# A change to a kernel

A Trainium2 kernel in raw Bass. Each change is traced through the code before it is run; then its result is given, and at the end why.

## The inputs

From the reference program:

~~~python
kernel_name = 'mk_seq_postln_d1_jaxref_r4_1a40e1'
_drawn_inputs = setup_inputs
def setup_inputs(seed: int=0):
    np.random.seed(seed)
    _w = jnp.asarray
    def _L0_attn_setup():
        import jax, jax.numpy as jnp
        import numpy as np
        import math
        B, N, E, D = (4, 2048, 256, 64)
        key = jax.random.key(seed)
        kx, kq, kk, kv, ko = jax.random.split(key, 5)
        x = jax.random.normal(kx, (B, N, E), dtype=jnp.float32)
        wq = jnp.sign(jax.random.normal(kq, (D, E), dtype=jnp.float32)) / math.sqrt(E)
        wk = jnp.sign(jax.random.normal(kk, (D, E), dtype=jnp.float32)) / math.sqrt(E)
        wv = jnp.sign(jax.random.normal(kv, (D, E), dtype=jnp.float32)) / math.sqrt(E)
        wo = jnp.sign(jax.random.normal(ko, (E, D), dtype=jnp.float32)) / math.sqrt(D)
        return {'x': x, 'wq': wq, 'wk': wk, 'wv': wv, 'wo': wo}
    _L0_attn_in = _L0_attn_setup()
    def _L0_ffn_setup():
        import jax, jax.numpy as jnp
        import numpy as np
        D_IN, D_HID = (256, 1024)
        def _ternary(key, shape):
            return jax.random.randint(key, shape, -1, 2).astype(jnp.float32)
        def _tlin(x, w, s):
            return jnp.einsum('bsi,oi->bso', x, w) * s
        key = jax.random.key(seed)
        ks = jax.random.split(key, 12)
        inv = lambda fan: 1.0 / np.sqrt(fan).astype(np.float32)
        return {'x': jax.random.normal(ks[0], (4, 512, D_IN), dtype=jnp.float32), 'w1_w': _ternary(ks[1], (D_HID, D_IN)), 'w1_s': jax.random.uniform(ks[2], (D_HID,), dtype=jnp.float32) * inv(D_IN), 'w2_w': _ternary(ks[3], (D_HID, D_IN)), 'w2_s': jax.random.uniform(ks[4], (D_HID,), dtype=jnp.float32) * inv(D_IN), 'h1_w': _ternary(ks[5], (D_HID, D_HID)), 'h1_s': jax.random.uniform(ks[6], (D_HID,), dtype=jnp.float32) * inv(D_HID), 'h2_w': _ternary(ks[7], (D_HID, D_HID)), 'h2_s': jax.random.uniform(ks[8], (D_HID,), dtype=jnp.float32) * inv(D_HID), 'w3_w': _ternary(ks[9], (D_IN, D_HID)), 'w3_s': jax.random.uniform(ks[10], (D_IN,), dtype=jnp.float32) * inv(D_HID)}
    _L0_ffn_in = _L0_ffn_setup()
    _d = {'L0_attn_x': _L0_attn_in['x'], 'L0_attn_wq': _L0_attn_in['wq'], 'L0_attn_wk': _L0_attn_in['wk'], 'L0_attn_wv': _L0_attn_in['wv'], 'L0_attn_wo': _L0_attn_in['wo'], 'L0_ffn_w1_w': _L0_ffn_in['w1_w'], 'L0_ffn_w1_s': _L0_ffn_in['w1_s'], 'L0_ffn_w2_w': _L0_ffn_in['w2_w'], 'L0_ffn_w2_s': _L0_ffn_in['w2_s'], 'L0_ffn_h1_w': _L0_ffn_in['h1_w'], 'L0_ffn_h1_s': _L0_ffn_in['h1_s'], 'L0_ffn_h2_w': _L0_ffn_in['h2_w'], 'L0_ffn_h2_s': _L0_ffn_in['h2_s'], 'L0_ffn_w3_w': _L0_ffn_in['w3_w'], 'L0_ffn_w3_s': _L0_ffn_in['w3_s']}
    _x0 = _d['L0_attn_x']
    _d['L0_attn_x'] = jax.random.normal(jax.random.fold_in(jax.random.key(seed), 1), (1, 4096, 256), dtype=_x0.dtype)
    del _x0
    return _d
def setup_inputs(seed=0):
    import zlib
    import numpy as np
    out = dict(_drawn_inputs(seed))
    spreads = {}
    factors = {'L0_ffn_w1_w': 8.0,
     'L0_ffn_w1_s': 8.0,
     'L0_ffn_w2_w': 8.0,
     'L0_ffn_w2_s': 8.0,
     'L0_ffn_h1_w': 8.0,
     'L0_ffn_h1_s': 8.0,
     'L0_ffn_h2_w': 8.0,
     'L0_ffn_h2_s': 8.0,
     'L0_ffn_w3_w': 8.0,
     'L0_ffn_w3_s': 8.0}
    for name, (base, spread) in spreads.items():
        noise = np.random.default_rng([zlib.crc32(name.encode()), seed]).standard_normal(out[name].shape)
        drawn = base * np.exp(spread * noise) if base else spread * noise
        out[name] = jnp.asarray(drawn.astype(out[name].dtype))
    for name, factor in factors.items():
        out[name] = (out[name] * factor).astype(out[name].dtype)
    return out
~~~

## The kernel

This version passes the check below. Parts that the changes do not touch are left out, as marked.

~~~python
import math
import concourse.bass as bass
from concourse import mybir
from contextlib import ExitStack
P = 128
TOK, E, D, HID = 4096, 256, 64, 1024
BLK = 512
NB = TOK // BLK
NP = NB // 2
TPB = BLK // P
EC = E // P
HC = HID // P
HALF = HID // 2
KH = HC // 2
EPS = 1e-5
CTX_SCALE = math.sqrt(3.0 / D)
NCST = 4
WCH = 1024
W1_AT, W2_AT = 0, EC * HID
FRONT = [*range(2, NB), 0, 1]
NPROD = 7
USES = 18
# ... lines 23 to 31 stand in the diff
WARM_START, WARM_TR, WARM_L1 = 7, 3, 4
TR1_AFTER = 5
def quarters(p):
    return (0, 1, 2, 3, 4, 5) if p % 2 == 0 else (1, 0, 3, 2, 5, 4)
def homes(p, l):
    a, b, c, d, e, f = quarters(p)
    return (a, b, c, d, e, f) if l == 0 else (f, e, b, a, c, d)
def slot_of(p, u):
    return (u - 2 if p == NP - 1 and u >= 16 else u) % SLOTS
def operand_home(p, u):
    if u < 2 * NPROD:
        x11, x21, x12, x22, t2, _ = homes(p, u // NPROD)
        return (x11, x21, t2, x11, x21, x12, x22)[u % NPROD]
    x11, x21, _, _, t2, c11 = homes(p, 1)
    return (c11, t2, x11, x21)[u - 2 * NPROD]
def build(nc, xT_in, xr_in, wkv_src, wq_in, wo_in, w1_in, w2_in, h1_in, h2_in, w3_src, sc_in, s3_in, out):
    f32, f32r, i32, u16 = mybir.dt.float32, mybir.dt.float32r, mybir.dt.int32, mybir.dt.uint16
    ALU, ACT, AX = mybir.AluOpType, mybir.ActivationFunctionType, mybir.AxisListType
    ctx = ExitStack()
    with ctx:
# ... lines 52 to 63 left out
        w12 = sb("w12", [P, 2 * EC * HID], f32r)
        w3_at = top[0]
        w3 = sb("w3", [P, HC, E], f32r)
# ... lines 67 to 72 left out
        R = [sb(f"R{i}", [P, 2, KH, BLK], f32r) for i in range(SLOTS)]
# ... lines 74 to 105 left out
        unit = [over(f"unit{i}", unit_at[i], [P, 4, HALF]) for i in range(NU)]
        beside = [over(f"beside{i}", beside_at[i], [P, HALF]) for i in range(NU)]
        scaled = U[:, 1, 2:4, :].rearrange("p a n -> p (a n)").rearrange("p (t e) -> p t e", e=E)
        ps = ctx.enter_context(nc.psum_tensor("ps", [P, 8, BLK], f32))
# ... lines 110 to 119 left out
        unit_in = [sem(f"unit_in{i}") for i in range(NU)]
        unit_out = [sem(f"unit_out{i}") for i in range(NU)]
# ... lines 122 to 124 left out
        combo_step, combos_made, bits_done = sem("combo_step"), sem("combos_made"), sem("bits_done")
        flagsum, fsum_done, flag_done = sem("flagsum"), sem("fsum_done"), sem("flag_done")
# ... lines 127 to 129 left out
        q_ready, qhi_done, qlo_done = sem("q_ready"), sem("qhi_done"), sem("qlo_done")
# ... lines 131 to 134 left out
        prod, cp_done, add_done, gelu_done = sem("prod"), sem("cp_done"), sem("add_done"), sem("gelu_done")
        w3a, w3c, w3b, w3_used = sem("w3a"), sem("w3c"), sem("w3b"), sem("w3_used")
        sum_done = [sem(f"sum_done{i}") for i in range(2)]
# ... lines 138 to 141 left out
        norm_done = [sem(f"norm_done{i}") for i in range(2)]
# ... lines 143 to 164 left out
        def n_gelu(L, i, j):
            return 16 * L + 4 * i + j + 1
# ... lines 167 to 187 left out
        def _(sp):
# ... lines 189 to 196 left out
            def load_w12(i):
                at = i * EC * HID
                sp.wait_ge(w12_relayed[i], 16)
                sp.dma_start(w12[:, at:at + EC * HID].bitcast(f32), w12_dram[:, at:at + EC * HID]).then_inc(w12_in[i], 16)
# ... lines 201 to 204 left out
            def load_unit(i):
                if i >= 6:
                    sp.wait_ge(l1_tile, 2 * HC * (i - 5))
                src = sources[i // KH].rearrange("p (h i n) -> p h i n", h=2, i=KH)[:, :, i % KH, :]
                sp.dma_start(unit[i][:, :, :].rearrange("p (h a) n -> p h (a n)", h=2), src).then_inc(unit_in[i], 16)
            def store_unit(i):
                sp.wait_ge(combos_made, i + 1)
                sp.dma_start(combos[:, i // KH, 0:4, i % KH, :], unit[i][:, :, :]).then_inc(unit_out[i], 16)
                sp.dma_start(combos[:, i // KH, 4, i % KH, :], beside[i][:, :]).then_inc(unit_out[i], 16)
# ... lines 214 to 223 left out
            def store_block(b):
                sp.wait_ge(norm_done[1], b + 1)
# ... lines 226 to 234 left out
            load_unit(0)
            sp.wait_ge(kv_ready, 1)
            load_x(FRONT[4], 0)
            sp.wait_ge(kv_ready, 2)
            load_x(FRONT[5], 1)
            load_unit(1)
            sp.wait_ge(kv_ready, 3)
            load_x(FRONT[6], 2)
            sp.wait_ge(kv_ready, 4)
            load_x(FRONT[7], 3)
            relay_w12(0)
            relay_w12(1)
            sp.wait_ge(kv_ready, 5)
            load_rows(0)
            load_unit(2)
            load_w12(0)
            sp.wait_ge(kv_ready, 6)
            load_rows(1)
            load_w12(1)
# ... lines 254 to 272 stand in the diff
            for p in range(NP):
                g = 2 * NPROD * p
                load_ring(g + 3)
                if p > 0:
                    store_block(2 * p - 2)
                load_ring(g + 4)
                if p > 0:
                    store_block(2 * p - 1)
                    if p < NP - 1:
                        sp.wait_ge(stored[0], 16 * p)
                        load_x(2 * p + 2, (2 * p + 2) % 4)
                load_ring(g + 5)
# ... lines 285 to 299 stand in the diff
                        sp.wait_ge(unit_out[5], UNIT_STORED)
                        sp.wait_ge(bits_done, n_bits("sums", 5))
                        sp.dma_start(w3[:, :, :].rearrange("p k e -> p (k e)").bitcast(f32), w3_dram).then_inc(w3_in, 16)
            store_block(NB - 2)
            for q in range(TPB):
                sp.wait_ge(tile_norm[1], q + 1)
                at = (NB - 1) * TPB * E + q * E
                sp.dma_start(out[:, at:at + E], xr[:, 3, q * E:(q + 1) * E]).then_inc(stored[1], 16)
            sp.wait_ge(stored[0], NP * 16)
            sp.wait_ge(stored[1], (NP - 1 + TPB) * 16)
        @block.gpsimd
        def _(pool):
            nc.gpsimd.memset(ident[:, :], 0.0).then_inc(made, 1)
            pool.wait_ge(made, 1)
            nc.gpsimd.affine_select(out=ident[:, :], in_=ident[:, :], compare_op=ALU.not_equal, fill=1.0, base=0,
                                    pattern=[[-1, P]], channel_multiplier=1).then_inc(made, 1)
            nc.gpsimd.memset(ones[:, :], 1.0).then_inc(made, 1)
            nc.gpsimd.memset(nhalf[:, :], -0.5).then_inc(made, 1)
# ... lines 318 to 320 left out
            def combine(i):
                w11, w21, w12_, w22 = (unit[i][:, a, :] for a in range(4))
                pool.wait_ge(unit_in[i], 16)
                pool.wait_ge(bits_done, n_bits("whole", i))
                if i in (4, 5):
                    pool.wait_ge(op_ready, 2)
                if i >= 6:
                    pool.wait_ge(h_made, 2 * HC)
                nc.gpsimd.tensor_tensor(beside[i][:, :], w11, w21, ALU.subtract).then_inc(combo_step, 1)
                pool.wait_ge(combo_step, 3 * i + 1)
                nc.gpsimd.tensor_tensor(w21, w21, w22, ALU.add).then_inc(combo_step, 1)
                pool.wait_ge(combo_step, 3 * i + 2)
                nc.gpsimd.tensor_tensor(w11, w21, w11, ALU.subtract).then_inc(combo_step, 1)
                pool.wait_ge(combo_step, 3 * i + 3)
                nc.gpsimd.tensor_tensor(w12_, w12_, w11, ALU.subtract).then_inc(combos_made, 1)
            def inverse_deviation(ln, n):
                k = (n - ln) % 2
                pool.wait_ge(aggr_done[ln], n)
                nc.gpsimd.tensor_tensor(ve[ln][:, k, :], mv[ln][:, k, :, 1], eps[:, :], ALU.add).then_inc(ve_done[ln], 1)
                pool.wait_ge(ve_done[ln], n)
                nc.gpsimd.tensor_tensor(rstd[ln][:, k, :], ve[ln][:, k, :], nhalf[:, :], ALU.pow).then_inc(rstd_done[ln], 1)
            def inverse_deviation_tilewise(ln):
                for q in range(TPB):
                    pool.wait_ge(tile_aggr[ln], q + 1)
                    nc.gpsimd.tensor_tensor(ve[ln][:, ln, q:q + 1], mv[ln][:, ln, q, 1:2], eps[:, 0:1], ALU.add).then_inc(tile_ve[ln], 1)
                    pool.wait_ge(tile_ve[ln], q + 1)
                    nc.gpsimd.tensor_tensor(rstd[ln][:, ln, q:q + 1], ve[ln][:, ln, q:q + 1], nhalf[:, 0:1], ALU.pow).then_inc(tile_rstd[ln], 1)
            def quarter_made(p, l, which, c):
                if l == 0:
                    pool.wait_ge(h_made, HC * (2 * p + which // 2) + KH * (which % 2) + c + 1)
                else:
                    pool.wait_ge(gelu_done, n_gelu(2 * p, (0, 1, 3, 2)[which], c))
            def differences(p, l):
                L = 2 * p + l
                x11, _, x12, x22, t2 = (quarter[i] for i in homes(p, l)[:5])
                for c in range(KH):
# ... lines 357 to 360 left out
                    pool.wait_ge(t_done, n_t(L, 2 * c))
                    if l == 1:
                        pool.wait_ge(lo_done, n_split(p, 5, c))
                    elif p > 0:
                        pool.wait_ge(lo_done, n_split(p - 1, 16, c))
                    else:
                        pool.wait_ge(unit_out[0], UNIT_STORED)
                        pool.wait_ge(bits_done, n_bits("sums", 0))
                    nc.gpsimd.tensor_tensor(t2[:, c, :], x22[:, c, :], x12[:, c, :], ALU.subtract).then_inc(t_done, 1)
            def further_differences(p, l):
                L, u0 = 2 * p + l, NPROD * l
                x11, x21, _, _, t2 = (quarter[i] for i in homes(p, l)[:5])
                for c in range(KH):
                    pool.wait_ge(lo_done, n_split(p, u0, c))
                    pool.wait_ge(t_done, n_t(L, 2 * c + 1))
                    nc.gpsimd.tensor_tensor(x11[:, c, :], t2[:, c, :], x11[:, c, :], ALU.subtract).then_inc(t_done, 1)
                for c in range(KH):
# ... lines 378 to 398 stand in the diff
                    inverse_deviation(0, 2 * p + 3)
                further_differences(p, 1)
                inverse_deviation(1, 2 * p + 1)
            inverse_deviation_tilewise(1)
        @block.scalar
        def _(act):
            taken = [0]
            def bits(src, s, col):
                if taken[0]:
                    act.wait_ge(bits_done, taken[0])
                taken[0] += 1
                nc.scalar.activation(junk[:, 0:src.shape[1]], src, ACT.Copy, accum_out=lowf[:, s, col:col + 1]).then_inc(bits_done, 1)
            def bits_of_w12(i):
                act.wait_ge(w12_in[i // EC], 16)
                bits(low_halves(w12[:, i * WCH:(i + 1) * WCH]), 0, i)
            def bits_of_whole(i):
                act.wait_ge(unit_in[i], 16)
                bits(low_halves(unit[i][:, :, :].rearrange("p a n -> p (a n)")), 1 + i // KH, 3 * (i % KH))
            def bits_of_sums(i):
                act.wait_ge(combos_made, i + 1)
                bits(low_halves(unit[i][:, 0:3, :].rearrange("p a n -> p (a n)")), 1 + i // KH, 3 * (i % KH) + 1)
                bits(low_halves(beside[i][:, :]), 1 + i // KH, 3 * (i % KH) + 2)
            def bits_of_w3(h):
                act.wait_ge(w3_in, 16)
                bits(low_halves(w3[:, h * KH:(h + 1) * KH, :].rearrange("p k e -> p (k e)")), 3, h)
            def hi_of_q(b, bank):
                act.wait_ge(q_ready, b + 1)
                if b >= 2:
                    act.wait_ge(op_ready, b - 1)
                if b in (2, 3):
                    act.wait_ge(unit_out[b + 2], UNIT_STORED)
                nc.scalar.copy(qs[b % 2][:, :], ps[:, bank, :]).then_inc(qhi_done, 1)
            def hi_of_transposed(b, bank):
                act.wait_ge(tr_ready, b + 1)
                if b in (2, 3):
                    act.wait_ge(unit_out[b + 4], UNIT_STORED)
                for c in range(EC):
                    nc.scalar.copy(x1T[b % 2][:, 0, c, :], ps[:, bank + c, :]).then_inc(trhi_done, 1)
            def silu(beta, j, base):
                act.wait_ge(l1_tile, 2 * HC * beta + 2 * j + 1)
                if beta > 0 or j >= 2:
                    act.wait_ge(h_made, HC * beta + j - 1)
                if beta == 2 and j == 0:
                    act.wait_ge(unit_out[6], UNIT_STORED)
                    act.wait_ge(unit_out[7], UNIT_STORED)
                nc.scalar.activation(sg[:, j % 2, :], ps[:, base + (2 * j) % 4, :], ACT.Silu, scale=sc[:, 0, j:j + 1]).then_inc(silu_done, 1)
            def slot_free(p, u):
                if p == NP - 1 and u >= 16:
                    act.wait_ge(w3a, NP)
                    return
                p, u = (p, u - SLOTS) if u >= SLOTS else (p - 1, u + USES - SLOTS)
# ... lines 450 to 461 left out
            def hi(p, u, c):
                L, n = 2 * p + u // NPROD, u % NPROD
                if u >= 2 * NPROD:
                    act.wait_ge(gelu_done, n_gelu(2 * p + 1, u - 2 * NPROD, c))
# ... lines 466 to 470 left out
                else:
                    act.wait_ge(gelu_done, n_gelu(2 * p, {0: 0, 1: 1, 6: 2}[n], c))
                slot_free(p, u)
                nc.scalar.copy(R[slot_of(p, u)][:, 0, c, :], quarter[operand_home(p, u)][:, c, :]).then_inc(hi_done, 1)
            def copy_out(L, i, j):
                act.wait_ge(prod, n_prod(L, (0, 2, 3)[i], j))
                if i == 1:
                    act.wait_ge(gelu_done, n_gelu(L, 0, j))
                elif L > 0:
                    act.wait_ge(gelu_done, n_gelu(L - 1, 3 if i == 0 else 2, j))
# ... lines 481 to 484 left out
                if i == 2 and L % 2 == 0 and L > 0:
                    act.wait_ge(sum_done[1], L)
                nc.scalar.copy(U[:, 1 if i == 2 else 0, j, :], ps[:, B + j, :]).then_inc(cp_done, 1)
            def gelu(p, l, i, j):
# ... lines 489 to 501 left out
                elif i == 1:
                    act.wait_ge(prod, n_prod(L, 4, j))
                    src, dst = ps[:, B + j, :], t2
                    act.wait_ge(lo_done, n_split(p, u0 + 2, j))
                    act.wait_ge(t_done, n_t(L, 15))
                elif i == 2:
                    act.wait_ge(add_done, n_add(L, 1, j))
                    src, dst = U[:, 1, j, :], x11
                    act.wait_ge(lo_done, n_split(p, u0 + 3, j))
                else:
                    act.wait_ge(add_done, n_add(L, 2, j))
                    src, dst = U[:, 0, j, :], x21
                    act.wait_ge(lo_done, n_split(p, u0 + 4, j))
                nc.scalar.activation(quarter[dst][:, j, :], src, ACT.Gelu, scale=sc[:, 2 + l, chunk:chunk + 1]).then_inc(gelu_done, 1)
            def hidden(p, l):
                L, u0 = 2 * p + l, NPROD * l
                more = p < NP - 1
                for j in range(KH):
# ... lines 520 to 541 stand in the diff
                            hi_of_q(2 * p + 2 + i, A + i)
                        else:
                            hi_of_transposed(2 * p + 2 + i, A + 2 * i)
                for j in range(KH):
# ... lines 546 to 558 stand in the diff
                    for c in range(KH):
                        hi(p, u0 + 9, c)
                for j in range(KH):
                    gelu(p, l, 3, j)
                    if l == 0:
                        hi(p, u0 + 8, j)
                    elif not more:
                        hi(p, u0 + 10, j)
            act.wait_ge(made, 6)
            nc.scalar.activation(rstd[1][:, 0, 0:1], ones[:, :], ACT.Silu)
            bits_of_whole(0)
            bits_of_sums(0)
            bits_of_whole(1)
# ... lines 572 to 600 stand in the diff
                if p < NP - 1:
                    beta = 2 * p + 2
                    for j in range(HC):
                        silu(beta, j, B)
                        hi(p, 15 + j // KH, j % KH)
                    for j in range(HC):
                        silu(beta + 1, j, B)
                        if j < KH:
                            hi(p, 17, j)
                        else:
                            hi(p + 1, 0, j - KH)
                    for c in range(KH):
                        hi(p + 1, 1, c)
        @block.vector
        def _(dve):
            def flag_out(s):
                dve.wait_ge(flagsum, s + 1)
                nc.vector.tensor_reduce(fsum[:, s:s + 1], flag_at(s), AX.X, ALU.max).then_inc(fsum_done, 1)
                dve.wait_ge(fsum_done, s + 1)
                nc.vector.tensor_scalar(flag[:, s:s + 1], fsum[:, s:s + 1], 0.0, None, ALU.is_gt).then_inc(flag_done, 1)
# ... lines 621 to 630 left out
            def residual1(b, bank):
                dve.wait_ge(op_ready, b + 1)
                dve.wait_ge(xf_in[b % 4], xf_rows(b))
                nc.vector.tensor_tensor(xr[:, b % 4, :], ps[:, bank:bank + 2, :].rearrange("p a n -> p (a n)"),
                                        xr[:, b % 4, :], ALU.add).then_inc(sum_done[0], 1)
            def residual2(b):
                if b % 2 == 0:
                    dve.wait_ge(w3a, b // 2 + 1)
                else:
                    dve.wait_ge(w3b, b // 2 + 1)
                nc.vector.tensor_tensor(scaled, rows_of(b), s3b[:, :].unsqueeze(1).broadcast_to([P, TPB, E]),
                                        ALU.mult).then_inc(w3_used, 1)
                dve.wait_ge(w3_used, b + 1)
                nc.vector.tensor_tensor(xr[:, b % 4, :], scaled.rearrange("p t e -> p (t e)"), xr[:, b % 4, :],
                                        ALU.add).then_inc(sum_done[1], 1)
            def stats(ln, b, n):
                y = xr[:, b % 4, :].rearrange("p (t e) -> p t e", e=E)
                dve.wait_ge(sum_done[ln], n)
                if n > 2:
                    dve.wait_ge(norm_done[ln], n - 2)
                elif b == 2:
                    dve.wait_ge(tile_norm[0], TPB)
                for q in range(TPB):
                    last = nc.vector.bn_stats(st[ln][:, b % 2, q, :], y[:, q, :])
                last.then_inc(stats_done[ln], 1)
                dve.wait_ge(stats_done[ln], n)
# ... lines 657 to 670 stand in the diff
                dve.wait_ge(silu_done, HC * beta + j + 1)
                dve.wait_ge(l1_tile, 2 * HC * beta + 2 * j + 2)
                nc.vector.scalar_tensor_tensor(quarter[dst][:, j % KH, :], ps[:, base + (2 * j + 1) % 4, :], sc[:, 1, j:j + 1],
                                               sg[:, j % 2, :], ALU.mult, ALU.mult).then_inc(h_made, 1)
            def lo(p, u, c):
                r = R[slot_of(p, u)]
                if p == 0 and u < 2:
                    chunks = KH * u + c + 1
                    dve.wait_ge(h_made, chunks)
                    nc.vector.tensor_copy(r[:, 0, c, :], quarter[operand_home(p, u)][:, c, :]).then_inc(hi_early, 1)
                    dve.wait_ge(hi_early, chunks)
                else:
                    dve.wait_ge(hi_done, n_hi(p, u, c))
                nc.vector.tensor_tensor(r[:, 1, c, :], quarter[operand_home(p, u)][:, c, :], r[:, 0, c, :].bitcast(f32),
                                        ALU.subtract).then_inc(lo_done, 1)
            def add_first(L, j):
                dve.wait_ge(cp_done, n_copy(L, 0, j))
                dve.wait_ge(prod, n_prod(L, 1, j))
# ... lines 689 to 697 left out
            def hidden(p, l):
# ... lines 699 to 701 left out
                if l == 0 and p > 0:
                    residual2(2 * p - 1)
                    stats(1, 2 * p - 1, 2 * p)
# ... lines 705 to 711 left out
                if l == 0 and p > 0:
                    normalise(1, 2 * p - 1, 2 * p)
                if l == 1 and more:
                    normalise(0, a, a)
                for j in range(KH):
                    lo(p, u0 + 4, j)
                if l == 1 and more:
                    normalise(0, b, b)
                for j in range(KH):
                    lo(p, u0 + 5, j)
                if more:
                    for i in range(2):
                        if l == 0:
                            lo_of_q(a + i, A + i)
                        else:
                            lo_of_transposed(a + i, A + 2 * i)
                for j in range(KH):
                    lo(p, u0 + 6, j)
                for j in range(KH + 1):
                    if j < KH:
                        add_fourth(L, j)
                    if j > 0:
# ... lines 734 to 741 stand in the diff
                if l == 1 and not more:
                    for c in range(KH):
                        lo(p, u0 + 8, c)
# ... lines 745 to 750 stand in the diff
                        lo(p, u0 + 8, j - 1)
                    if j > 0 and l == 1 and not more:
                        lo(p, u0 + 10, j - 1)
                if l == 0 and more:
                    stats(0, a, a)
                    stats(0, b, b)
            nc.vector.memset(zeros[:, :], 0.0).then_inc(zeros_made, 1)
            for f in range(NB):
                dve.wait_ge(kv_ready, f + 1)
                if f >= 2:
                    dve.wait_ge(et_ready, f - 1)
                nc.vector.tensor_copy(kv[f % 2][:, :], ps[:, f % 2, :]).then_inc(kv_out, 1)
            dve.wait_ge(et_ready, NB)
            nc.vector.tensor_copy(ET[:, :, :], ps[0:D, 2, 0:D].unsqueeze(1).broadcast_to([D, 2, D])).then_inc(et_out, 1)
            dve.wait_ge(t1_ready, 1)
            nc.vector.tensor_scalar(T1[:, :], ps[:, 3, 0:E], CTX_SCALE, None, ALU.mult).then_inc(t1_out, 1)
            dve.wait_ge(t1_out, 1)
            nc.vector.tensor_copy(T1s[:, 0, :], T1[:, :]).then_inc(t1_split, 1)
# ... lines 769 to 771 left out
            def normalised_tilewise(ln, b, add, early):
                y = xr[:, b % 4, :].rearrange("p (t e) -> p t e", e=E)
                def normalise_tile(q):
                    dve.wait_ge(tile_rstd[ln], q + 1)
                    nc.vector.tensor_scalar(y[:, q, :], y[:, q, :], mv[ln][:, ln, q, 0:1], rstd[ln][:, ln, q:q + 1],
                                            ALU.subtract, ALU.mult).then_inc(tile_norm[ln], 1)
                for q in range(TPB):
                    add(q, y[:, q, :]).then_inc(tile_sum[ln], 1)
                    dve.wait_ge(tile_sum[ln], q + 1)
                    nc.vector.bn_stats(st[ln][:, ln, q, :], y[:, q, :]).then_inc(tile_stats[ln], 1)
                    dve.wait_ge(tile_stats[ln], q + 1)
                    nc.vector.bn_aggr(mv[ln][:, ln, q, :], st[ln][:, ln, q, :]).then_inc(tile_aggr[ln], 1)
                    if 1 <= q <= early:
                        normalise_tile(q - 1)
                    elif ln == 0:
                        lo_of_q(1, 7)
                for q in range(early, TPB):
                    normalise_tile(q)
            def attention_residual(q, y):
                dve.wait_ge(*((op_tile, q + 1) if q < TPB - 1 else (op_ready, 1)))
                return nc.vector.tensor_tensor(y, ps[:, q, 0:E], y, ALU.add)
            def down_residual(q, y):
                dve.wait_ge(w3b, NP - 1 + q + 1)
                nc.vector.tensor_tensor(scaled[:, q, :], tail_rows(q), s3b[:, :], ALU.mult).then_inc(tile_scaled, 1)
                dve.wait_ge(tile_scaled, q + 1)
                return nc.vector.tensor_tensor(y, scaled[:, q, :], y, ALU.add)
            dve.wait_ge(xf_in[0], xf_rows(0))
            normalised_tilewise(0, 0, attention_residual, TPB - 1)
            flag_out(0)
            lo_of_transposed(0, 6)
            residual1(1, 4)
            dve.wait_ge(cst_in, 16 * NCST)
            for j in range(HC):
# ... lines 805 to 811 stand in the diff
            for j in range(HC):
                gate(0, 1, j, A)
                lo(0, j // KH, j % KH)
                if j == 4:
                    flag_out(1)
            for p in range(NP):
                hidden(p, 0)
                hidden(p, 1)
                if p < NP - 1:
                    beta = 2 * p + 2
                    for j in range(HC):
# ... lines 823 to 838 stand in the diff
            stats(1, NB - 2, NB - 1)
            normalise(1, NB - 2, NB - 1)
            normalised_tilewise(1, NB - 1, down_residual, 1)
        @block.tensor
        def _(pe):
            def q_products(b, chunks, bank):
                xt = xr[:, (b + 2) % 4 if b < 2 else b % 4, :].rearrange("p (t c n) -> p t c n", c=EC, t=TPB)
                for c in chunks:
                    last = nc.tensor.matmul(ps[:, bank, :], wq[:, c, :], xt[:, :, c, :], start=c == 0, stop=c == EC - 1)
                    if c == EC - 1:
                        last.then_inc(q_ready, 1)
            def kv_products(f):
                if f == 0:
                    pe.wait_ge(x_first, 16)
                else:
                    pe.wait_ge(xf_in[f % 4], 16 * (f // 4 + 1))
                if f >= 2:
                    pe.wait_ge(kv_out, f - 1)
                xt = xr[:, f % 4, :].rearrange("p (t c n) -> p t c n", c=EC, t=TPB)
                for q in range(TPB):
                    if f == 0 and q == 1:
                        pe.wait_ge(xf_in[0], 16)
                    for c in range(EC):
                        last = nc.tensor.matmul(ps[:, f % 2, q * P:(q + 1) * P], xt[:, q, c, :], wkv[:, c, :],
                                                start=c == 0, stop=c == EC - 1)
                last.then_inc(kv_ready, 1)
            def energy(f):
                pe.wait_ge(kv_out, f + 1)
                for q in range(TPB):
                    k, v = kv[f % 2][:, q * P:q * P + D], kv[f % 2][:, q * P + D:(q + 1) * P]
                    last = nc.tensor.matmul(ps[0:D, 2, 0:D], v, k, start=(f == 0 and q == 0),
                                            stop=(f == NB - 1 and q == TPB - 1))
                last.then_inc(et_ready, 1)
# ... lines 872 to 874 left out
            def attention_out(b, to, tilewise=False):
                pe.wait_ge(qlo_done, b + 1)
                for q in range(TPB):
                    for part in range(2):
                        if tilewise and q == 0:
                            pe.wait_ge(t1_split, part + 1)
                        last = nc.tensor.matmul(to(q), qs[b % 2][:, q * P:(q + 1) * P], T1s[:, part, :],
                                                start=part == 0, stop=part == 1)
                    if tilewise and q < TPB - 1:
                        last.then_inc(op_tile, 1)
                last.then_inc(op_ready, 1)
            def transposes(b, bank, tilewise=False):
                if not tilewise:
                    pe.wait_ge(norm_done[0], b)
                y = xr[:, b % 4, :].rearrange("p (t e) -> p t e", e=E)
                for q in range(TPB):
                    if tilewise:
                        pe.wait_ge(tile_norm[0], q + 1)
                    for c in range(EC):
                        last = nc.tensor.transpose(ps[:, bank + c, q * P:(q + 1) * P], y[:, q, c * P:(c + 1) * P], ident[:, :])
                    if tilewise and q < TPB - 1:
                        keep_clock(WARM_TR, 0)
                last.then_inc(tr_ready, 1)
            def flag_sum(s):
                pe.wait_ge(bits_done, (n_bits("w12", 3), n_bits("sums", KH - 1), n_bits("sums", NU - 1), n_bits("w3", 1))[s])
                at = lowf[:, :, :].rearrange("p s c -> p (s c)") if s == 3 else lowf[:, s, :]
                nc.tensor.matmul(flag_at(s), ones[:, :], at, start=True, stop=True).then_inc(flagsum, 1)
# ... lines 902 to 910 left out
            def l1_free(beta, t):
# ... lines 912 to 917 left out
                elif beta > 0:
                    pe.wait_ge(gelu_done, n_gelu(2 * p - 1, 1, t))
            def l1(beta, base, view, side=None):
                for t in range(2 * HC):
                    j, at = t // 2, (W1_AT, W2_AT)[t % 2]
                    l1_free(beta, t)
                    for c in range(EC):
# ... lines 925 to 928 left out
                        w = view(w12[:, at + c * HID + j * P:at + c * HID + (j + 1) * P])
                        for part in range(2):
                            last = nc.tensor.matmul(ps[:, base + t % 4, :], w, view(x1T[beta % 2][:, part, c, :]),
                                                    start=c == 0 and part == 0, stop=c == EC - 1 and part == 1)
                    last.then_inc(l1_tile, 1)
                    if side is not None:
                        side(t)
            def bank_free(p, l, n, j):
                L = 2 * p + l
                if n == 0 and l == 0:
                    if j == 0:
                        pe.wait_ge(h_made, 2 * HC * (p + 1))
                        if p == 0:
                            pe.wait_ge(sum_done[0], 1)
                            pe.wait_ge(trlo_done, 2 * EC)
                elif n == 0:
                    pe.wait_ge(gelu_done, n_gelu(L - 1, 1, j))
                    if p < NP - 1 and j == 0:
                        pe.wait_ge(sum_done[0], 2 * p + 3)
# ... lines 948 to 951 left out
                        else:
                            pe.wait_ge(w3_used, 2 * p)
                elif n == 1:
                    pe.wait_ge(add_done, n_add(L - 1, 2, j))
                elif n in (2, 3, 4):
                    pe.wait_ge(cp_done, n_copy(L, n - 2, j))
                elif n == 5:
                    pe.wait_ge(add_done, n_add(L, 0, j))
                    if p < NP - 1 and j == 0:
                        if l == 0:
                            pe.wait_ge(qlo_done, 2 * p + 4)
                        else:
                            pe.wait_ge(trlo_done, EC * (2 * p + 4))
                else:
                    pe.wait_ge(add_done, n_add(L, 1, j))
            def product(p, l, n, view):
                L, u = 2 * p + l, NPROD * l + n
# ... lines 969 to 974 stand in the diff
                    for k in range(KH):
                        if j == 0:
                            pe.wait_ge(lo_done, n_split(p, u, k))
                        w = view(ring[:, g % SLOTS, k, j * P:(j + 1) * P])
                        for part in range(2):
                            last = nc.tensor.matmul(ps[:, bank + j, :], w, view(R[slot_of(p, u)][:, part, k, :]),
                                                    start=n in (0, 1, 5) and k == 0 and part == 0,
                                                    stop=n in (1, 4, 6) and k == KH - 1 and part == 1, skip_group_check=True)
                    last.then_inc(prod, 1)
            def hidden(p, l, view):
                L = 2 * p + l
                more = p < NP - 1
                a, b = 2 * p + 2, 2 * p + 3
                for n in range(4):
                    product(p, l, n, view)
                if more:
                    for i in range(2):
                        if l == 0:
                            pe.wait_ge(xf_in[(a + i) % 4], xf_T(a + i))
                            pe.wait_ge(add_done, n_add(L, 0, i))
                            q_products(a + i, range(EC), A + i)
                        else:
                            pe.wait_ge(add_done, n_add(L, 0, 2 * i + 1))
# ... lines 998 to 1010 stand in the diff
                    pe.wait_ge(gelu_done, n_gelu(L, 1, 0))
                    flag_sum(3)
                if not more and l == 1:
                    w3_half(NB - 2, 0, view)
                    w3_half(NB - 2, 1, view)
                product(p, l, 6, view)
            def w3_half(b, half, view):
                p, u = b // 2, 14 + 2 * (b % 2) + half
                at = {14: 0, 15: KH, 16: KH, 17: 0}[u]
                first = u in (14, 16)
                slot = R[slot_of(p, u)]
                if first and b < NB - 2:
                    for j in range(2 * (b % 2), 2 * (b % 2) + 2):
                        pe.wait_ge(add_done, n_add(2 * p + 1, 2, j))
                elif first:
                    for j in range(2 * (b % 2), 2 * (b % 2) + 2):
                        pe.wait_ge(gelu_done, n_gelu(2 * p + 1, 1, j))
# ... lines 1028 to 1031 left out
                for x in range(KH):
                    for y in range(TPB):
# ... lines 1034 to 1036 left out
                        w = view(w3[:, at + k, :])
                        for part in range(2):
                            last = nc.tensor.matmul(tail_rows(q) if b == NB - 1 else rows_of(b)[:, q, :], view(slot[:, part, k, q * P:(q + 1) * P]), w,
                                                    start=first and k == 0 and part == 0 and (q % 2 == 0 or b == NB - 1),
                                                    stop=not first and k == KH - 1 and part == 1, skip_group_check=True)
                    if tail:
                        last.then_inc(w3b, 1)
                if u == 15:
                    last.then_inc(w3a, 1)
                if u == 16:
                    last.then_inc(w3c, 1)
                if u == 17 and not tail:
                    last.then_inc(w3b, 1)
# ... lines 1050 to 1068 left out
            flag_sum(0)
            keep_clock(WARM_L1, 1)
            load_flag(0)
            def first_l1(view):
# ... lines 1073 to 1076 left out
                def flag_side(t):
                    if t == HC:
                        pe.wait_ge(trlo_done, 2 * EC)
                        flag_sum(1)
# ... lines 1081 to 1132 left out
~~~

## The check

Each version is built for the chip and then run in the instruction-level simulator with its race detector on. The run must end, and the outputs must be finite and agree with the reference within bounds. A version can fail by a data race, a semaphore race, a deadlock, NaN or inf, wrong values, a read of memory that it has not written, or a refusal by the build. The simulator fills memory that was never written with NaN and refuses most reads of bytes that still belong to an earlier tile. The race detector takes semaphore waits and drains, with what follows from them, as order. Queue order serves between TensorE's matmuls and transposes, except in the row-tile case below; on another engine it does not order a compute instruction's write after an earlier compute instruction's read, whatever the distance. It also counts as data races, when nothing orders them, two engines on one PSUM bank and 32-partition quadrant, reads included; two matmuls from different row tiles of one tiling mode into one bank and quadrant; and two Pool instructions in which different Q7 cores both read or both write the same 16 partitions, the cores being counted from each operand's start partition. A wait on an engine's compute instruction covers its earlier compute instructions. Most reads of SBUF or PSUM bytes last written under another tensor's name are refused, padding included.

## Change 1, to the kernel above

~~~diff
--- before.py
+++ after.py
@@ -23,9 +23,9 @@
 SLOTS = 3
 NU = 2 * KH
 BITS = 3 * KH
-BIT_ORDER = [("whole", 0), ("sums", 0), ("whole", 1), ("sums", 1), ("whole", 2), *[("w12", i) for i in range(4)],
-             ("sums", 2), ("whole", 3), ("sums", 3), ("whole", 4), ("sums", 4), ("whole", 5), ("sums", 5), ("whole", 6),
-             ("whole", 7), ("sums", 6), ("sums", 7), ("w3", 0), ("w3", 1)]
+BIT_ORDER = [("whole", 0), ("sums", 0), ("whole", 1), ("sums", 1), *[("w12", i) for i in range(4)],
+             ("whole", 2), ("whole", 3), ("sums", 2), ("sums", 3), ("whole", 4), ("sums", 4), ("whole", 5), ("whole", 6),
+             ("whole", 7), ("sums", 5), ("sums", 6), ("sums", 7), ("w3", 0), ("w3", 1)]
 def n_bits(what, i):
     upto = BIT_ORDER.index((what, i)) + 1
     return sum(2 if kind == "sums" else 1 for kind, _ in BIT_ORDER[:upto])
@@ -254,19 +254,18 @@
             load_unit(3)
             store_unit(0)
             store_unit(1)
+            load_unit(4)
             relay_hidden(0)
+            load_unit(5)
             store_unit(2)
-            load_unit(4)
             load_ring(0)
             load_ring(1)
             store_unit(3)
-            load_unit(5)
             load_ring(2)
             load_unit(6)
             store_unit(4)
             load_unit(7)
             relay_hidden(1)
-            store_unit(5)
             load_x(2, 2)
             load_x(3, 3)
             sp.dma_start(w3_dram, w3_src).then_inc(w3_relayed, 16)
@@ -285,15 +284,18 @@
                 if 0 < p < NP - 1:
                     sp.wait_ge(stored[1], 16 * p)
                     load_x(2 * p + 3, (2 * p + 3) % 4)
+                if p == 0:
+                    store_unit(5)
                 load_ring(g + 6)
                 if p == 0:
                     store_unit(6)
-                    store_unit(7)
                 if p < NP - 1:
                     for b in (2 * p + 2, 2 * p + 3):
                         sp.wait_ge(q_ready, b + 1)
                         load_rows(b)
                 for n in range(7, 14 if p == NP - 1 else 17):
+                    if p == 0 and n == 8:
+                        store_unit(7)
                     load_ring(g + n)
                     if p == 0 and n == 9:
                         sp.wait_ge(w3_relayed, 16)
@@ -378,21 +380,20 @@
                     pool.wait_ge(lo_done, n_split(p, u0 + 1, c))
                     nc.gpsimd.tensor_tensor(x21[:, c, :], x21[:, c, :], t2[:, c, :], ALU.subtract).then_inc(t_done, 1)
             combine(0)
+            combine(1)
             inverse_deviation_tilewise(0)
-            combine(1)
             combine(2)
             inverse_deviation(0, 1)
             combine(3)
             combine(4)
-            combine(5)
             for p in range(NP):
                 differences(p, 0)
                 if p > 0:
                     inverse_deviation(1, 2 * p)
                 further_differences(p, 0)
                 if p == 0:
-                    combine(6)
-                    combine(7)
+                    for i in range(5, NU):
+                        combine(i)
                 differences(p, 1)
                 if p < NP - 1:
                     inverse_deviation(0, 2 * p + 2)
@@ -520,22 +521,20 @@
                     copy_out(L, 0, j)
                     hi(p, u0 + 2, j)
                 if L == 0:
-                    bits_of_sums(5)
+                    bits_of_whole(5)
                 for j in range(KH):
                     gelu(p, l, 0, j)
                     hi(p, u0 + 3, j)
-                if L == 0:
-                    bits_of_whole(6)
                 for j in range(KH):
                     copy_out(L, 1, j)
                     hi(p, u0 + 4, j)
                 if L == 0:
-                    bits_of_whole(7)
+                    bits_of_whole(6)
                 for j in range(KH):
                     copy_out(L, 2, j)
                     hi(p, u0 + 5, j)
                 if L == 0:
-                    bits_of_sums(6)
+                    bits_of_whole(7)
                 if more:
                     for i in range(2):
                         if l == 0:
@@ -546,13 +545,16 @@
                     gelu(p, l, 1, j)
                     hi(p, u0 + 6, j)
                 if L == 0:
-                    bits_of_sums(7)
+                    bits_of_sums(5)
                 if L == 1:
                     for h in range(2):
                         bits_of_w3(h)
                 for j in range(KH):
                     gelu(p, l, 2, j)
                     hi(p, u0 + 7, j)
+                if L == 0:
+                    bits_of_sums(6)
+                    bits_of_sums(7)
                 if l == 1 and not more:
                     for c in range(KH):
                         hi(p, u0 + 8, c)
@@ -572,29 +574,28 @@
             hi_of_q(0, 6)
             hi_of_q(1, 7)
             bits_of_sums(1)
-            bits_of_whole(2)
             for i in range(4):
                 bits_of_w12(i)
             act.wait_ge(cst_in, 16 * NCST)
             hi_of_transposed(0, 6)
             for j in range(HC):
                 silu(0, j, A)
-                if j == 1:
+                if j == 0:
+                    bits_of_whole(2)
+                if j == 2:
+                    bits_of_whole(3)
+                if j == 5:
                     bits_of_sums(2)
-                if j == 3:
-                    bits_of_whole(3)
                 if j == 6:
                     hi_of_transposed(1, 6)
-                if j == 7:
-                    bits_of_sums(3)
             for j in range(HC):
                 silu(1, j, A)
-                if j == 1:
+                if j == 0:
+                    bits_of_sums(3)
+                if j == 2:
                     bits_of_whole(4)
-                if j == 5:
+                if j == 7:
                     bits_of_sums(4)
-                if j == 7:
-                    bits_of_whole(5)
             for p in range(NP):
                 hidden(p, 0)
                 hidden(p, 1)
@@ -657,14 +658,13 @@
                 for q in range(TPB):
                     last = nc.vector.bn_aggr(mv[ln][:, b % 2, q, :], st[ln][:, b % 2, q, :])
                 last.then_inc(aggr_done[ln], 1)
-            def normalise(ln, b, n, tiles=range(TPB)):
+            def normalise(ln, b, n):
                 y = xr[:, b % 4, :].rearrange("p (t e) -> p t e", e=E)
                 dve.wait_ge(rstd_done[ln], n)
-                for q in tiles:
+                for q in range(TPB):
                     last = nc.vector.tensor_scalar(y[:, q, :], y[:, q, :], mv[ln][:, b % 2, q, 0:1], rstd[ln][:, b % 2, q:q + 1],
                                                    ALU.subtract, ALU.mult)
-                if tiles[-1] == TPB - 1:
-                    last.then_inc(norm_done[ln], 1)
+                last.then_inc(norm_done[ln], 1)
             def gate(p, beta, j, base):
                 x11, x21, x12, x22 = homes(p, 0)[:4]
                 dst = ((x11, x21), (x12, x22))[beta % 2][j // KH]
@@ -734,8 +734,6 @@
                         lo(p, u0 + 7, j - 1)
                 if p == 0 and l == 1:
                     flag_out(3)
-                if p == 0 and l == 0:
-                    flag_out(2)
                 if l == 0 and more:
                     residual1(a, B)
                     residual1(b, B + 2)
@@ -745,6 +743,8 @@
                     for c in range(KH):
                         lo(p, u0 + 9, c)
                 for j in range(KH + 1):
+                    if L == 0 and j == KH - 1:
+                        flag_out(2)
                     if j < KH:
                         add_third(L, j)
                     if j > 0 and l == 0:
@@ -805,7 +805,7 @@
                 gate(0, 0, j, A)
                 if j == 0:
                     stats(0, 1, 1)
-                if j == 3:
+                if j == 4:
                     normalise(0, 1, 1)
                 if j == 7:
                     lo_of_transposed(1, 6)
@@ -823,16 +823,14 @@
                         gate(p + 1, beta, j, B)
                         lo(p, 15 + j // KH, j % KH)
                     residual2(2 * p)
+                    stats(1, 2 * p, 2 * p + 1)
+                    normalise(1, 2 * p, 2 * p + 1)
                     for j in range(HC):
                         gate(p + 1, beta + 1, j, B)
                         if j < KH:
                             lo(p, 17, j)
                         else:
                             lo(p + 1, 0, j - KH)
-                        if j == 1:
-                            stats(1, 2 * p, 2 * p + 1)
-                        if j >= KH:
-                            normalise(1, 2 * p, 2 * p + 1, (j - KH,))
                     for c in range(KH):
                         lo(p + 1, 1, c)
             residual2(NB - 2)
@@ -969,6 +967,9 @@
                 g = NPROD * L + n
                 bank = B if n in (0, 2, 3, 4) else A
                 for j in range(KH):
+                    if L == 0 and n == 6 and j == KH - 1:
+                        pe.wait_ge(sum_done[0], 3)
+                        flag_sum(2)
                     bank_free(p, l, n, j)
                     if j == 0:
                         pe.wait_ge(ring_in[g % SLOTS], 16 * (g // SLOTS + 1))
@@ -998,13 +999,8 @@
                             transposes(a + i, A + 2 * i)
                 product(p, l, 4, view)
                 product(p, l, 5, view)
-                if p == 0 and l == 0:
-                    pe.wait_ge(gelu_done, n_gelu(L, 1, KH - 1))
-                    flag_sum(2)
                 if l == 0 and more:
                     for i in range(2):
-                        if p == 0 and i == 1:
-                            pe.wait_ge(fsum_done, 3)
                         pe.wait_ge(gelu_done, n_gelu(L, 1, 2 * i + 1))
                         attention_out(a + i, lambda q, at=B + 2 * i: ps[:, at + q // 2, q % 2 * E:(q % 2 + 1) * E])
                 if p == 0 and l == 1:
~~~

### Trace

1. Hunks in order:
 - `BIT_ORDER`: the ACT bit-count order, hence every `n_bits` value.
 - SP front: `load_unit(4)` and `load_unit(5)` move up, `store_unit(5)` moves out.
 - SP p=0: `store_unit(5)` before `load_ring(6)`, `store_unit(7)` between `load_ring(7)` and `load_ring(8)`.
 - Pool: `combine(1)` before the tilewise deviation, `combine(5)` beside 6 and 7.
 - ACT `hidden` and l1 loops: bit passes move.
 - DVE: `normalise` loses `tiles`, first normalise goes from j=3 to j=4, `flag_out(2)` moves into the third-add loop, LN1 statistics are grouped before the second gate loop.
 - PE: `flag_sum(2)` moves into product n=6 at j=3, and the `fsum_done` 3 wait goes.

2. Does the ACT order equal `BIT_ORDER`? ACT issues whole0, sums0, whole1, sums1 and w12 0-3. In silu(0) come whole2 (j=0), whole3 (j=2), sums2 (j=5). In silu(1) come sums3 (j=0), whole4 (j=2), sums4 (j=7). In `hidden(0,0)` come whole5, whole6, whole7, sums5, sums6, sums7, then w3 twice in L=1. The list is the same. Counts are 1, 3, 4, 6, 10 (w12), 11, 12, 14, 16, 17, 19, 20, 21, 22, 24, 26, 28, 30. Each pass waits for its predecessor through `taken`, so junk and `bits_done` stay ordered.

3. Can Pool's early chain lock? `combine(1)` needs `unit_in[1]` and bits 4; neither depends on the tilewise deviation. `combine(2)` needs bits 11, issued after `silu(0,0)`, which needs the x1T of block 0 and so the tilewise deviation, already earlier on Pool. `inverse_deviation(0,1)` follows and needs `stats(0,1,1)` at gate 0. `combine(3)` needs bits 12 from after `silu(0,2)`. `combine(4)` needs bits 17 from after `silu(1,2)` and `op_ready` 2. No cycle appears here.

4. Does normalising at j=4 starve PE? `gate(0,0,4)` needs `l1_tile` 10, tile t=9; formerly gate 3 needed t=7. The `transposes(1,6)` call is in left-out lines. The constant `TR1_AFTER = 5` cannot mean t=5, since the passing code needed t=7 first; read as a pair index it means t=10 or 11, late enough. ACT waits for `tr_ready` 2 only after `silu(0,6)`; gate 5 needs silu 6, already issued. The exact call site is not printed.

5. `flag_sum(1)` fires at t=8 once `trlo_done` is 4, so it belongs to block 1, because `lo_of_transposed(1,6)` comes after the last gate of block 0. It needs bits 16, from sums3 after `silu(1,0)`, whose requirement is `l1_tile` 17, the first tile of block 1. `flag_out(1)` follows gate j=4, which needs `l1_tile` 26, that is t=9, after the flag sum. This closes.

6. SP: `store_unit(2)` waits for combos 3, which rests on silu(0,0); w12, rows and units 2 and 3 were issued earlier. The loads of units 4 and 5 now sit after combos 2 instead of 3 and 4, so the implied completion of the tilewise deviation is lost. Does their memory hold front-phase data? `unit_at` and the overlays are left out. Printed users are guarded: `combine` waits `op_ready` 2 for 4 and 5, `hi_of_q` waits `unit_out[4]` and `unit_out[5]`, and w3's load waits `unit_out[5]` and bits 24. No printed access conflicts.

7. `hi_of_q(3)` needs `unit_out[5]`, now stored after `load_ring(5)`. That ring load should await product 2, already behind ACT's `copy_out(L, 2, j)`. Combos 6 need `combine(5)`: bits 20 from whole5 just after the first copies, and `further_differences(0,0)`, which needs only early splits. It does not need sums5. No cycle.

8. `load_ring(7)` now precedes `store_unit(7)`. Does it read a combination of unit 7? In the front, rings 0 and 1 are loaded before `store_unit(3)` and ring 2 after it. The new place is before `load_ring(8)`, so only n=0 precedes it, inside the same pattern for L=1. `hi_of_transposed(3)` needs `unit_out[7]` in L=1 after product 3; combos 8 depend on nothing that late.

9. `flag_sum(2)` waits for bits 28 before product 6's j=3. ACT does sums6 and sums7 after `gelu(0,0,2,·)`, which needs add index 1 (product 5), not product 6. Combos 8 need bits 22 and `h_made` 16. `gelu` 3 needs product 6 but comes after sums7. DVE has performed `add_third(0..2)` from products already issued, then `flag_out(2)`, then `add_third(3)`. The matmul precedes product 6 at j=3, so DVE and PE meet without a cycle.

10. Which bank does that sum use? Formerly it followed gelu 1 at j=3 and only attention block i=1 awaited `fsum_done` 3, so B+2 or B+3. Now `sum_done[0]` must reach 3: residual1 of blocks 1, 2, 3 gives 1, 2, 3, so both banks are read out. The Trainium skill's PSUM page states that two engines on one bank and quadrant collide; product 6 uses bank A, so PE's write meets no reader in B.

11. The next B write is product(0,1,0). Is it ordered after DVE's read of the flag? `bank_free` gives `gelu_done` and `sum_done` 3, and `lo(0,7,·)` also precedes `flag_out(2)`; none covers the read. However, flag 2 covers h2, and the view for L=1 must be chosen by it: `load_flag(0)` follows `flag_sum(0)` before the first l1. The matching load for flag 2 is in left-out lines; it would wait for `flag_done`, which follows `fsum_done` 3 and so the PSUM read. Nothing printed contradicts this, though the wait itself is unseen.

12. DVE LN1: `residual2(2p)` raises `sum_done[1]`, stats wait for it, and the normalise waits `rstd_done[1]` 2p+1. Pool reaches that after `further_differences(p,1)`, before any block-beta+1 gate. The last of four tiles increments `norm_done` once per block, as before. The store's wait and the deviation parity are unchanged.

13. Bounds and operands: no new tensor, shape or dtype; `lowf` columns are unchanged and all of s=2 is written by bits 28.

14. The forecast is a pass. The riskiest new access is the flag 2 sum in bank B: `pe.wait_ge(sum_done[0], 3)` closes its front, and the flag load before layer 1 is expected to close its back. Residual risk lies in that load and in the overlays beneath units 4 and 5, where a data race would show first.

Verdict before the run: it passes the check (chance of passing: 71 in 100).

### Result

The version failed with a data race.

~~~text
RaceCondition: Single-core race (core 0)
READ(beside5_108) without proper synchronization with prior op WRITE(qs1_66) which is DVE instruction #106, but this READ is only synchronized with DVE instructions through #100.
Prior Instruction I-3046 : DVE TensorTensor wait:S[qhi_done]>=4 out=[dt.float32r@qs1_66_set+32768:[[512, 64], [1, 512]]] in=[dt.float32@ps_set+262656:[[4096, 64], [1, 512]], dt.float32@qs1_66_set+32768:[[512, 64], [1, 512]]] op=AluOpType.subtract  update:S[qlo_done]++1
Current Instruction I-1187 : ACT Activation wait:S[bits_done]>=23 out=[dt.uint8@junk_68_set:[[2048, 128], [1, 512]], dt.float32@lowf_85_set+29:[[48, 128], [1, 1]]] in=[dt.uint16@beside5_108_set:[[1024, 128], [2, 512]], 0, 1, 0] func=ActivationFunctionType.Copy  update:S[bits_done]++1
~~~

## Trying a fix

The message sets ACT's read of `beside5` against DVE #106, the write of `qs1` that raises `qlo_done`. The ACT pass waits for `bits_done` 23, so it is the second pass of `bits_of_sums(5)`, which makes 24. The two names share bytes. In `hidden(0,0)` the change moved that call behind `hi_of_q(3)`, whose `unit_out[5]` wait covers the store's read but not the count's. ACT and then DVE thus overwrite the combination before it is counted. A repair must count it first and order `hi_of_q(3)`'s write after the read; ACT's queue alone does not. Placing the call after `bits_of_whole(7)` keeps `BIT_ORDER`; a `bits_done` wait in `hi_of_q` supplies the order. Units 6 and 7 are counted before `hi_of_transposed(2)` and `hi_of_transposed(3)`, so they need no move.

~~~diff
--- before.py
+++ after.py
@@ -429,4 +429,5 @@
                 if b in (2, 3):
                     act.wait_ge(unit_out[b + 2], UNIT_STORED)
+                    act.wait_ge(bits_done, n_bits("sums", b + 2))
                 nc.scalar.copy(qs[b % 2][:, :], ps[:, bank, :]).then_inc(qhi_done, 1)
             def hi_of_transposed(b, bank):
@@ -536,4 +537,5 @@
                 if L == 0:
                     bits_of_whole(7)
+                    bits_of_sums(5)
                 if more:
                     for i in range(2):
@@ -545,6 +547,4 @@
                     gelu(p, l, 1, j)
                     hi(p, u0 + 6, j)
-                if L == 0:
-                    bits_of_sums(5)
                 if L == 1:
                     for h in range(2):
~~~

`hi_of_q(3)` now waits for 24, and `qhi_done` 4 carries that order to DVE's write. For b=2 the count is 19, already reached. The moved call waits for combos 6; `combine(5)` needs bits 20 and early splits, none of which rests on `hi_of_q(2)`, and `hi_of_q(3)` already needed its store. A deadlock is therefore unlikely. The remaining risk is a second race in left-out overlays or at the end of the flag 2 bank's use. Chance of passing: 80 in 100.

The patched version passed the check.

The run found no race and the waits close; the patched version was not run on a chip. The patch cures the fault. It takes `bits_of_sums(5)` part of the way back towards its first place: `hi_of_q(2)` now comes behind that count and so behind `combine(5)`. A call between the two copies would spare that, if the left-out overlay lines keep unit 5 clear of `qs[0]`; that was not run. For b=2 the new wait adds nothing. No run tested the wait or the move alone.

## Why change 1 failed

Bytes may pass to a new owner only when every reader of the old contents has finished: the store and the bit count. In the first kernel `bits_of_sums(5)` stood before the copies, and `bits_of_whole(6)` waited for its `bits_done`. The check's race detector decides the case. The order would be wrong on a chip too: the Trainium skill's PSUM page calls ScalarE strict FIFO, so the count would run over q data.

The trace in hindsight. Step 6 went wrong. It cited "`hi_of_q` waits `unit_out[4]` and `unit_out[5]`" as a guard and ended "No printed access conflicts". The assumption was that a finished store frees the bytes, but `bits_of_sums(5)` is a second reader of the same unit.

The neighbouring w3 load, cited in the same step, waits for `unit_out[5]` and also `n_bits("sums", 5)`, which shows that both readers must finish. Step 2 had the new ACT order but compared it only with `BIT_ORDER`, and step 7 followed `hi_of_q(3)` for deadlock only. Setting `hi_of_q(2 * p + 2 + i, A + i)` beside the later `bits_of_sums(5)` would have shown the reversal: the waits on `unit_out[b + 2]` announce the sharing although the overlay lines are absent.

The counts of step 2 hold, and the patched version keeps them. Step 14 carried the error of step 6 into its forecast of a pass and called the flag 2 sum the riskiest new access, though it rightly named the overlays beneath units 4 and 5 as a place where a race could show.

To carry over. When a read pass over an overlaid buffer moves later on its queue, list the new owner's first writes now issued before it, and check that those writes are ordered after every old reader, by a wait of their own or through an earlier one, and not only after the store.
